# First-batch prologue reworked: all tile preparation, counts and level decisions moved into the first tile

A Trainium2 kernel in raw Bass, reviewed for correctness before it was run.

## The reference

~~~python
import numpy as np
import jax
import jax.numpy as jnp
def _softmax(x, axis=-1):
    return jax.nn.softmax(x, axis=axis)
def _gelu(x):
    return jax.nn.gelu(x, approximate=True)
def _silu(x):
    return jax.nn.silu(x)
def _sigmoid(x):
    return jax.nn.sigmoid(x)
def _layernorm(x, axis=-1, eps=1e-05):
    m = jnp.mean(x, axis=axis, keepdims=True)
    v = jnp.var(x, axis=axis, keepdims=True)
    return (x - m) / jnp.sqrt(v + eps)
def _scatter_add(tgt, idx, src, axis=0):
    return tgt.at[idx].add(src)
def _segment_sum(src, seg, n):
    return jax.ops.segment_sum(src, seg, n)
kernel_name = 'mk_adj_resnorm_d1_adj_r2_5afd79'
def setup_inputs(seed: int=0):
    np.random.seed(seed)
    _w = jnp.asarray
    def _rec_inputs():
        import jax
        import jax.numpy as jnp
        _gk = jax.random.key(seed)
        x = -0.0005146 + 1 * jax.random.normal(jax.random.fold_in(_gk, 1), (8, 1024, 128), jnp.float32)
        _w = (1.0 + jnp.arange(1024, dtype=jnp.float32)) ** (-0.5)
        _w = _w / _w.mean()
        _pij = jnp.clip(0.0078125 * _w[:, None] * _w[None, :], 0.0, 1.0)
        _a = jax.random.uniform(jax.random.fold_in(_gk, 2), (8, 1024, 1024)) < _pij
        adj = _a.astype(jnp.int32)
        return (x, adj)
    x, adj = _rec_inputs()
    def _L0_gnn_setup():
        import jax, jax.numpy as jnp
        import numpy as np
        B, N, C, OUT, S = (4, 1024, 128, 128, 25)
        DENSITY = 0.008
        key = jax.random.key(seed)
        kA, kX, kW = jax.random.split(key, 3)
        A = jax.random.bernoulli(kA, DENSITY, (B, N, N)).astype(jnp.int32)
        X = jax.random.normal(kX, (B, N, C), dtype=jnp.float32)
        W = jax.random.normal(kW, (2 * C, OUT), dtype=jnp.float32) * np.float32(1.0 / np.sqrt(2 * C))
        b = jnp.zeros((OUT,), dtype=jnp.float32)
        return {'A': A, 'X': X, 'W': W, 'b': b}
    _L0_gnn_all = _L0_gnn_setup()
    _L0_gnn_in = {k: v for k, v in _L0_gnn_all.items() if k in ('W', 'b')}
    del _L0_gnn_all
    return {'x': x, 'adj': adj, 'L0_gnn_W': _L0_gnn_in['W'], 'L0_gnn_b': _L0_gnn_in['b']}
def reference(x, adj, L0_gnn_W, L0_gnn_b):
    import jax
    import jax.numpy as jnp
    def _L0_gnn_ref(A, X, W, b):
        import jax, jax.numpy as jnp
        import numpy as np
        B, N, C, OUT, S = (4, 1024, 128, 128, 25)
        DENSITY = 0.008
        mask = A != 0
        neg_inf = jnp.float32(-jnp.inf)
        pri = -jnp.arange(N, dtype=jnp.float32)
        scores = jnp.where(mask, pri, neg_inf)
        vals, idx = jax.lax.top_k(scores, S)
        valid = vals > neg_inf
        feats = jax.vmap(lambda x, i: x[i])(X, idx)
        feats = jnp.where(valid[..., None], feats, neg_inf)
        agg = feats.max(axis=2)
        degree = mask.sum(axis=-1)
        agg = jnp.where((degree <= S)[..., None], jnp.maximum(agg, 0.0), agg)
        h = jnp.concatenate([X, agg], axis=-1)
        out = jax.nn.relu(jnp.einsum('bnf,fo->bno', h, W) + b)
        return out
    x = _layernorm(x + _L0_gnn_ref(adj, x, L0_gnn_W, L0_gnn_b), axis=-1)
    return x
_drawn_inputs = setup_inputs
def setup_inputs(seed=0):
    import zlib
    import numpy as np
    out = dict(_drawn_inputs(seed))
    spreads = {'L0_gnn_b': (0.0, 0.1)}
    factors = {}
    for name, (base, spread) in spreads.items():
        noise = np.random.default_rng([zlib.crc32(name.encode()), seed]).standard_normal(out[name].shape)
        drawn = base * np.exp(spread * noise) if base else spread * noise
        out[name] = jnp.asarray(drawn.astype(out[name].dtype))
    for name, factor in factors.items():
        out[name] = (out[name] * factor).astype(out[name].dtype)
    return out
~~~

## The kernel before

This version passed the check below.

Parts that the change does not touch are left out, as marked.

~~~python
import concourse.bass as bass
from concourse import mybir
from contextlib import ExitStack
F32 = mybir.dt.float32
BF16 = mybir.dt.bfloat16
I32 = mybir.dt.int32
U32 = mybir.dt.uint32
ALU = mybir.AluOpType
ACT = mybir.ActivationFunctionType
AX = mybir.AxisListType
P = 128
K = 25
EPS = 1e-5
BIG = 3.0e38
MARK = 256
RANKS8 = 8
ROUNDS = -(-(K + 1) // RANKS8)
LAST_STEP = 2 * ROUNDS
BANK = 4
PARTS = 3
BANKS = 2
BUFFERS = 3
FRONT = 7
DEPTHS = {1: (12, 7, 6, 6, 6, 5, 5, 5),
# ... lines 25 to 27 left out
DEEPER = 2
TURNS = {1: 0, 3: 1}
LOW = 6
HIGH_BLOCKS = 2
ACT_RANKS = 2
SHARED = {1: (((0, 11), (3, 5), (4, 6), (5, 5), (7, 5)), ((0, 12), (1, 7), (3, 6), (4, 5), (6, 5))),
# ... lines 34 to 36 left out
SHARES = max(len(shared) for shared in SHARED.values())
# ... lines 38 to 65 left out
def build(nc, x, adj, W, b, out):
    B, N, C = x.shape
    NT = N // P
    MT = NT - 1
    MAIN = B * MT
    EXTRA = NT * DEEPER // (2 * BANK)
    LEVELS = 2
    VIOLS = NT + 1 + SHARES
    GROUPS = {s: groups(DEPTHS[s], SHARED[s]) for s in range(1, NT)}
    COUNT = {s: len(GROUPS[s]) for s in range(1, NT)}
    FIRST = {s: sum(COUNT[t] for t in range(1, s)) for s in range(1, NT)}
    BATCH_GROUPS = sum(COUNT.values())
    MAX_GROUPS = max(COUNT.values())
    HOTS = {s: DEPTHS[s][0] - ACT_RANKS for s in DEPTHS}
    RANKS = max(d[0] for d in DEPTHS.values())
    assert FRONT == MT
    SLOTS = {s: [max(n + place for kb, r, n, place in group) for group in GROUPS[s]] for s in GROUPS}
# ... lines 83 to 86 left out
    KINDS = [[t for t in DEPTHS if DEPTHS[t] == d] for d in sorted(set(DEPTHS.values()), reverse=True)]
# ... lines 88 to 90 left out
    ALIKE = [(min(alike), max(alike)) for alike in ([t for t in SHARED if SHARED[t] == SHARED[a]] for a in (1, 2, 4))]
    REACHES = 1 + sum(len(slot) for a, z in ALIKE for slot in SHARED[a])
    TABLES = 8 + sum(len(runs(DEPTHS[kind[0]])) for kind in KINDS)
# ... lines 94 to 98 left out
    with ctx:
        def sb(name, shape, dt):
            return ctx.enter_context(nc.sbuf_tensor(name, shape, dt))
        def psum(name, shape, dt):
            return ctx.enter_context(nc.psum_tensor(name, shape, dt))
        def sem(name):
            return ctx.enter_context(nc.semaphore(name))
# ... lines 106 to 132 left out
        V = sb("V", [P, 2, MT, NT, P], BF16)
# ... lines 134 to 172 left out
        NV = LEVELS * MT * VIOLS
# ... lines 174 to 233 left out
        s_ft = sem("redo_transposed")
        def pos(i, q, s):
            return 2 * MT * i + MT * q + (s - 1)
        def par(q, s):
            return (MT * q + s - 1) % 2
        def nth(i, q, s):
            return MT * i + (MT * q + s - 1) // 2 + 1
        def pair_no(i, q, s, p):
            return 2 * BATCH_GROUPS * i + BATCH_GROUPS * q + FIRST[s] + p
        def hot_no(i, q, s, r):
            each = sum(HOTS.values())
            return 2 * each * i + each * q + sum(HOTS[t] for t in range(1, s)) + r - ACT_RANKS
        def ranks_needed(s, p):
            return max(r + n for kb, r, n, place in GROUPS[s][p])
        def slots_of(q, s, p):
            return pairs[(BATCH_GROUPS * q + FIRST[s] + p) % BUFFERS][:, 0:SLOTS[s][p]]
        PLACES = [(BATCH_GROUPS * q + FIRST[s] + p) % BUFFERS for q in range(2) for s in range(1, NT) for p in range(COUNT[s])]
        def since_last_use(q, s, p):
            g = BATCH_GROUPS * q + FIRST[s] + p
            return next(k for k in range(1, len(PLACES)) if PLACES[g - k] == PLACES[g])
        def picked_two_before(i, q, s):
            return pair_no(i, q, s - 1, 0) if s > 1 else pair_no(i, q, 1, 0) - COUNT[MT]
        def ahead(i, q, s, k):
            t = s - 1 + k
            b = q + t // MT
            i, q, s = i + b // 2, b % 2, t % MT + 1
            return None if isinstance(i, int) and 2 * i + q >= B else (i, q, s)
        def to_prepare(i, q, s):
            if is_first(i, q):
                return [(0, n // MT, n % MT + 1) for n in (2 * s - 1, 2 * s) if n < 2 * MT]
            t = ahead(i, q, s, FRONT)
            return [t] if t else []
        def levels_at(i, q, s):
            return ({1: (1, 2), 3: (3, 5), 4: (6, MT)} if is_first(i, q) else {1: (1, MT)}).get(s)
        def level_pass(i, q, s):
            return {1: 1, 3: 2, 4: 3}[s] if is_first(i, q) else 2 * i + q + 3
        SEQUENCE = [*range(1, MT), 0, MT]
        ORDER = {t: SEQUENCE.index(t) for t in range(NT)}
        def run(eng, step):
            step(0, 0, False)
            step(0, 1, False)
            with eng.Fori(1, B // 2 - 1) as i:
                step(i, 0, False)
                step(i, 1, False)
            step(B // 2 - 1, 0, False)
            step(B // 2 - 1, 1, True)
        def following(i, q):
            return (i, 1) if q == 0 else (i + 1, 0)
        def preceding(i, q):
            return (i, 0) if q == 1 else (i - 1, 1)
        def is_first(i, q):
            return isinstance(i, int) and i == 0 and q == 0
        block = ctx.enter_context(nc.Block())
        @block.sync
        def _(sp):
# ... lines 289 to 294 left out
            def transpose_mask(i, q, s):
                n = pos(i, q, s)
                sp.wait_ge(s_mask, n + 1)
                sp.nop(nofuse=True)
# ... lines 299 to 312 left out
            def step(i, q, last):
                ni, nq = following(i, q)
                for s in range(1, NT):
                    for t in to_prepare(i, q, s):
                        to_load, to_turn = ahead(*t, 3), ahead(*t, 1)
                        if to_load:
                            sp.wait_ge(s_mask, pos(*to_load) - 1)
                            load_adj(*to_load)
                        if to_turn:
# ... lines 322 to 350 left out
        def _(pool):
            pool.memset(ident[:, :], 0.0).then_inc(s_ptab, 1)
            pool.memset(iota_work[:, :], 1.0).then_inc(s_ptab, 1)
            pool.iota(falling[:, :], [[-1, N]], base=N, channel_multiplier=0,
                      allow_small_or_imprecise_dtypes=True).then_inc(s_falling, 1)
            pool.memset(ones_row[:, :], 1.0).then_inc(s_tab, 1)
            pool.memset(ones_bf[:, :], 1.0).then_inc(s_tab, 1)
# ... lines 358 to 370 left out
            pool.iota(row_base[:, :], [[N, B]], base=N, channel_multiplier=0,
                      allow_small_or_imprecise_dtypes=True).then_inc(s_tab, 1)
            for kind in KINDS:
                depths = DEPTHS[kind[0]]
# ... lines 375 to 377 left out
            pool.wait_ge(s_tab, TABLES - 1)
            pool.tensor_scalar(depth_tab[:, 1], depth_tab[:, 0], float(DEEPER), None, ALU.add).then_inc(s_tab, 1)
            redone = pool.alloc_register("redone")
            pool.reg_mov(redone, 0)
# ... lines 382 to 388 left out
            def split_low(i, q):
                wait(s_mid, 2 * i + q + 1)
                for t in range(NT):
                    pool.tensor_tensor(x_part[:, q, 2, t], x_rest[:, t], x_part[:, q, 1, t], ALU.subtract
                                       ).then_inc(s_split, 1)
            def gather(w, signal, ks):
                for k in ks:
# ... lines 396 to 398 left out
            GATHER = -(-K // 5)
# ... lines 400 to 406 left out
            def redo(i, q, s):
                m = pos(i, q, s)
                if levels_at(i, q, s):
                    wait(s_level, level_pass(i, q, s))
                lv = pool.value_load(level[0:1, q, s - 1:s], min_val=0, max_val=LEVELS)
                with pool.If(lv == LEVELS):
# ... lines 413 to 425 left out
            def residual(i, q, t):
                n = NT * (2 * i + q) + ORDER[t]
                wait(s_relu, n + 1)
                pool.tensor_tensor(y_sb[:, q, t], relu_sb[:, ORDER[t] % 2], x_sb[:, q, t], ALU.add).then_inc(s_y, 1)
            def step(i, q, last):
                ni, nq = following(i, q)
# ... lines 432 to 447 left out
            def split_bias():
                wait(s_bias, 16 * PARTS)
                hi, mid, low = (bias_part[:, k] for k in range(PARTS))
                pool.tensor_scalar(hi, bias[:, :], 0.0, None, ALU.add).then_inc(s_bstep, 1)
                pool.wait_ge(s_bstep, 1)
                pool.tensor_tensor(bias_rest[:, :], bias[:, :], hi, ALU.subtract).then_inc(s_bstep, 1)
                pool.wait_ge(s_bstep, 2)
                pool.tensor_scalar(mid, bias_rest[:, :], 0.0, None, ALU.add).then_inc(s_bstep, 1)
                pool.wait_ge(s_bstep, 3)
                pool.tensor_tensor(low, bias_rest[:, :], mid, ALU.subtract).then_inc(s_bstep, 1)
# ... lines 458 to 476 left out
        def _(act):
            def make_mask(i, q, s):
                n = pos(i, q, s)
                early = isinstance(n, int) and n < 2
# ... lines 481 to 483 left out
                nc.scalar.activation(mask[:, par(q, s)], adj_sb[:, par(q, s)].bitcast(U32), ACT.Sign).then_inc(s_mask, 1)
            def copy_V(i, q, s, h):
                n = pos(i, q, s)
                act.wait_ge(s_Vp, 2 * n + h + 1)
                if not (isinstance(n, int) and n < 2 * MT):
                    act.wait_ge(s_agg, n - 2 * MT + 1)
                nc.scalar.activation(V[:, q, s - 1, 4 * h:4 * h + 4], p_V[:, :].rearrange("p (b i) -> p b i", i=P),
                                     ACT.Copy).then_inc(s_V, 1)
            def copy_xt(i, q, h):
                act.wait_ge(s_xt, 2 * (2 * i + q) + h + 1)
# ... lines 494 to 496 left out
                nc.scalar.activation(xt_sb[:, q, 4 * h:4 * h + 4], p_V[:, :].rearrange("p (b i) -> p b i", i=P),
                                     ACT.Copy).then_inc(s_xtc, 1)
            def split_high(i, q):
                act.wait_ge(s_x[q], 16 * (i + 1))
# ... lines 501 to 506 left out
            def first_rank(i, q, s):
                m = pos(i, q, s)
                act.wait_ge(s_V, 2 * m + 2)
                if not (isinstance(m, int) and m < 2):
                    act.wait_ge(s_pair, picked_two_before(i, q, s))
                nc.scalar.activation(hot[:, par(q, s), 0], V[:, q, s - 1], ACT.Relu, bias=first_bias[:, 0:1],
                                     scale=-1.0).then_inc(s_hot1, 1)
            def second_distance(i, q, s):
                m = pos(i, q, s)
                if not (isinstance(m, int) and m == 0):
                    act.wait_ge(s_hot2, m)
                nc.scalar.activation(distance[:, :, :], V[:, q, s - 1], ACT.Square, bias=second_bias[:, 0:1]
                                     ).then_inc(s_distance, 1)
            def second_rank(i, q, s):
                m = pos(i, q, s)
                act.wait_ge(s_distance, m + 1)
                nc.scalar.activation(hot[:, par(q, s), 1], distance[:, :, :], ACT.Relu, bias=one[:, 0:1],
                                     scale=-1.0).then_inc(s_hot2, 1)
            def relu(i, q, t):
                n = NT * (2 * i + q) + ORDER[t]
                if t == 0:
                    act.wait_ge(s_out0, 2 * i + q + 1)
                else:
                    act.wait_ge(s_out, pos(i, q, t) + 1)
                if not (isinstance(n, int) and n < 2):
                    act.wait_ge(s_y, n - 1)
                nc.scalar.activation(relu_sb[:, ORDER[t] % 2], p_out, ACT.Relu).then_inc(s_relu, 1)
            def step(i, q, last):
                ni, nq = following(i, q)
                pi, pq = preceding(i, q)
                for s in range(1, NT):
                    m = pos(i, q, s)
                    nxt = ahead(i, q, s, 1)
                    a, b = (to_prepare(i, q, s) + [None, None])[:2]
                    early = is_first(i, q) and s == 1
                    if early:
                        copy_V(*a, 0)
                        copy_V(*a, 1)
                    if nxt:
                        first_rank(*nxt)
                        second_distance(*nxt)
                    if s == 1 and not is_first(i, q):
                        relu(pi, pq, 0)
                    if s == 2 and not is_first(i, q):
                        relu(pi, pq, MT)
                    if a and not early:
                        copy_V(*a, 0)
                    if nxt:
                        second_rank(*nxt)
                    if b and not early:
                        copy_V(*a, 1)
                    if a and ahead(*a, 2):
                        make_mask(*ahead(*a, 2))
                    if s in TURNS:
                        copy_xt(i, q, TURNS[s])
                    if s == MT:
                        act.wait_ge(s_agg0t, 2 * i + q + 1)
                        nc.scalar.activation(agg0_t[:, :], p_xt, ACT.Copy).then_inc(s_agg0c, 1)
                    if not is_first(i, q):
                        before = 2 * i + q - 1
                        if s in (2, 3):
                            means(before, pq, range(4 * (s - 2), 4 * (s - 1)))
                        if s in (4, 5):
                            squares(before, pq, range(4 * (s - 4), 4 * (s - 3)))
                        if s == 5:
                            deviation(before, pq)
                    if b:
                        copy_V(*b, 0)
                        copy_V(*b, 1)
                        make_mask(*ahead(*b, 2))
                    elif a:
                        copy_V(*a, 1)
                    if s > 1:
                        relu(i, q, s - 1)
                    if s in (6, 7) and not is_first(i, q):
                        normalise(2 * i + q - 1, pq, range(4 * (s - 6), 4 * (s - 5)))
                    if last and s == MT - 1:
                        means(B - 1, 1, range(0, 4))
                    if last and s == MT:
                        squares(B - 1, 1, range(0, 4))
                    if s == 3 and not last:
                        split_high(ni, nq)
# ... lines 589 to 621 left out
            act.wait_ge(s_Vp, 1)
            nc.scalar.activation(V[:, 0, 0, 0:BANK], pairs[1][:, 0:BANK], ACT.Copy).then_inc(s_V, 1)
            act.wait_ge(s_tab, TABLES)
            first_rank(0, 0, 1)
# ... lines 626 to 638 left out
        def _(dve):
            def one_hots(i, q, s, ranks):
                u = par(q, s)
                m = pos(i, q, s)
                for r in ranks:
                    if r == ACT_RANKS:
                        if not (isinstance(m, int) and m < 2):
                            dve.wait_ge(s_pair, picked_two_before(i, q, s))
                        dve.wait_ge(s_V, 2 * m + 2)
                    blocks = sum(d > r for d in DEPTHS[s])
                    dst = hot[:, u, r, 0:blocks] if r < LOW else hot_high[:, u, r - LOW, 0:blocks]
# ... lines 650 to 661 left out
            def extra_reduce(i, q, s):
                for p in range(EXTRA):
                    dve.wait_ge(s_xpair, EXTRA * pos(i, q, s) + p + 1)
                    dve.tensor_reduce(more[:, :, p], pairs[p][:, 0:2 * BANK]
                                      .rearrange("f k i -> f i k"), AX.X, ALU.max).then_inc(s_xused, 1)
# ... lines 667 to 669 left out
            def step_written(batch, st):
                if st > 0:
                    dve.wait_ge(s_ex, LAST_STEP * batch + st)
            def extraction(w, batch, steps, bp, drained=True):
                def after_last(st):
                    if drained:
                        dve.drain()
                for st in steps:
# ... lines 678 to 688 left out
                    else:
# ... lines 690 to 700 left out
                        dve.scalar_tensor_tensor(out=g_idx[w][:, :], in0=pick[:, :], scalar=-1.0,
                                                 in1=row_base[:, bass.ds(batch, 1)].to_broadcast([P, K]),
                                                 op0=ALU.mult, op1=ALU.add
                                                 ).then_inc(s_idx0 if w == 0 else s_fidx, 1)
                        continue
                    if w == 0:
                        ins.then_inc(s_ex, 1)
            def gathered_max(w, bp, signal, steps):
                feat = g_feat[w]
                for st in steps:
# ... lines 711 to 717 left out
                    elif st == 4:
                        dve.tensor_tensor(g_max[w][:, :], feat[:, 0], feat[:, 1], ALU.max
                                          ).then_inc(s_g0max if w == 0 else s_fstep, 1)
                    else:
                        dve.tensor_scalar(g_agg[w][:, :], g_max[w][:, :], g_bound[w][:, bp, 0:1],
                                          g_bound[w][:, bp, 1:2], ALU.max, ALU.mult).then_inc(signal, 1)
            def redo(i, q, s):
                m = pos(i, q, s)
                dve.wait_ge(s_fadj, m + 1)
                extraction(1, 2 * i + q, range(LAST_STEP + 1), 0)
                dve.wait_ge(s_fg, m + 1)
                gathered_max(1, 0, s_fagg, range(6))
                dve.wait_ge(s_ft, m + 1)
                for p in range(COUNT[s]):
                    last = dve.tensor_copy(part[:, par(q, s), :, p], p_xt)
                last.then_inc(s_xdone, 1)
            def merge(i, q, s):
                m = pos(i, q, s)
                dve.wait_ge(s_used, pair_no(i, q, s, COUNT[s]))
                dve.wait_ge(s_xdone, m + 1)
                dve.tensor_reduce(agg_t[:, par(q, s)], part[:, par(q, s), :, 0:COUNT[s]], AX.X,
                                  ALU.max).then_inc(s_agg, 1)
            def count_violations(i, q, s):
                a, z = levels_at(i, q, s)
                tiles, cells = slice(a - 1, z), slice((a - 1) * NT, z * NT)
                dve.wait_ge(s_cnt, MT * (2 * i + q) + z)
                if not is_first(i, q):
                    dve.wait_ge(s_relu, NT * (2 * i + q) - 1)
                elif s > 1:
                    dve.wait_ge(s_relu, s - 2)
                cnt = p_cnt.rearrange("p (o t b) -> p o t b", o=1, b=NT)
                if is_first(i, q):
                    dve.wait_ge(s_reach, REACHES)
                dve.tensor_tensor(reached[:, :, cells], p_cnt[:, cells].rearrange("p (o c) -> p o c", o=1)
                                  .to_broadcast([P, SHARES, (z - a + 1) * NT]), reach_tab[:, :, cells], ALU.is_ge)
                for lv in range(LEVELS):
                    dve.tensor_tensor(viol[:, lv, tiles, 0:NT], cnt[:, 0, tiles], depth_tab[:, lv, tiles], ALU.is_gt)
                dve.tensor_reduce(degree[:, tiles], cnt[:, 0, tiles], AX.X, ALU.add)
                dve.drain()
                dve.tensor_reduce(sharing[:, :, tiles], reached[:, :, cells].rearrange("p j (t b) -> p j t b", b=NT), AX.X, ALU.add)
                dve.drain()
                dve.tensor_scalar(viol[:, 1, tiles, NT + 1:].rearrange("p t j -> p j t"), sharing[:, :, tiles], 1.5, None, ALU.is_gt)
                for lv in range(LEVELS):
                    last = dve.tensor_scalar(viol[:, lv, tiles, NT], degree[:, tiles], float(K), None, ALU.is_gt)
                last.then_inc(s_viol, 1)
            def set_levels(i, q, s):
                a, z = levels_at(i, q, s)
                dve.wait_ge(s_vp, level_pass(i, q, s))
                dve.tensor_reduce(vsum[:, :, :], p_viol.rearrange("p (l t b) -> p l t b", l=LEVELS, b=VIOLS),
                                  AX.X, ALU.add)
                dve.drain()
                dve.tensor_scalar(vsum[:, :, :], vsum[:, :, :], 1.0, None, ALU.min)
                dve.drain()
                dve.scalar_tensor_tensor(out=level[:, q, a - 1:z], in0=vsum[:, 1, a - 1:z], scalar=float(LEVELS), in1=vsum[:, 0, a - 1:z],
                                         op0=ALU.mult, op1=ALU.max).then_inc(s_level, 1)
            def affine(q, count, a=0, z=NT):
                dve.wait_ge(s_std, count)
                dve.reciprocal(rstd[:, q, a:z], std[:, q, a:z])
                dve.drain()
                dve.tensor_tensor(shift[:, q, a:z], mean_neg[:, q, a:z], rstd[:, q, a:z], ALU.mult
                                  ).then_inc(s_affine, 1)
            GATHERED = {(6, 0): (0,), (6, 1): (1,), (6, 2): (2, 3), (7, 0): (4, 5)}
            EXTRACT = {1: {4: 0}, 2: {1: 1, 4: 2}, 3: {3: 3}, 4: {3: 4}, 5: {1: 5, 3: 6}, 6: {}, 7: {1: 7, 3: 8}}
            FIRST_EXTRACT = {1: {}, 2: {2: 0}, 3: {0: 1, 2: 2}, 4: {0: 3, 2: 4}, 5: {0: 5, 2: 6}, 6: {}, 7: {1: 7, 2: 8}}
            FIRST_STEPS = {(1, 0): 3, (1, 1): 4, (1, 2): 5, (1, 3): 6, (1, 4): 7, (2, 0): 8}
            def step(i, q, last):
                ni, nq = following(i, q)
                pi, pq = preceding(i, q)
                begin = is_first(i, q)
                for s in range(1, NT):
                    m = pos(i, q, s)
                    nxt = (i, q, s + 1) if s < MT else None if last else (ni, nq, 1)
                    steps = {} if last else FIRST_EXTRACT[s] if begin else EXTRACT[s]
                    gaps = COUNT[s] - 1
                    for p in range(COUNT[s]):
                        if p in steps:
                            step_written(2 * i + q + 1, steps[p])
                        reduce_group(i, q, s, p)
                        if p == 0:
                            if s > 1:
                                merge(i, q, s - 1)
                            elif not begin:
                                merge(pi, pq, MT)
                        if levels_at(i, q, s) and p == 1:
                            count_violations(i, q, s)
                        if p == (COUNT[s] - 1 if levels_at(i, q, s) else 1):
                            lv = load_level(i, q, s)
                        if (s, p) in GATHERED:
                            if GATHERED[s, p][0] == 0:
                                dve.wait_ge(s_g0, 16 * K * (2 * i + q + 1))
                            gathered_max(0, q, s_agg0, GATHERED[s, p])
                        late = 2 if begin and s == 1 else 0
                        if late <= p < gaps and nxt:
                            one_hots(*nxt, range(ACT_RANKS + (p - late) * HOTS[nxt[2]] // (gaps - late),
                                                 ACT_RANKS + (p - late + 1) * HOTS[nxt[2]] // (gaps - late)))
                        if levels_at(i, q, s) and p == (COUNT[s] - 2 if s == 1 else 1):
                            set_levels(i, q, s)
                        if begin and (s, p) in FIRST_STEPS:
                            step_written(0, FIRST_STEPS[s, p])
                            extraction(0, 0, (FIRST_STEPS[s, p],), 0, False)
                        if p in steps:
                            if steps[p] == 0:
                                dve.wait_ge(s_ex, LAST_STEP * (2 * i + q + 1))
                                dve.wait_ge(s_adj0, 16 * (2 * i + q + 2))
                            extraction(0, 2 * i + q + 1, (steps[p],), nq, False)
                        if p == 0 and s == 6 and not begin:
                            affine(pq, 2 * i + q)
                    with dve.If(lv > 0):
# ... lines 826 to 840 left out
            def load_level(i, q, s):
                if levels_at(i, q, s):
                    dve.wait_ge(s_level, level_pass(i, q, s))
                    dve.nop(nofuse=True)
                return dve.value_load(level[0:1, q, s - 1:s], min_val=0, max_val=LEVELS)
# ... lines 846 to 853 left out
            dve.wait_ge(s_Vp, 2)
            dve.tensor_copy(V[:, 0, 0, BANK:2 * BANK], pairs[1][:, BANK:2 * BANK]).then_inc(s_V, 1)
            dve.wait_ge(s_mid, 1)
            dve.tensor_tensor(x_part[:, 0, 2], x_rest[:, :, :], x_part[:, 0, 1], ALU.subtract).then_inc(s_split, NT)
            one_hots(0, 0, 1, range(ACT_RANKS, DEPTHS[1][0]))
            dve.wait_ge(s_tab, TABLES)
            run(dve, step)
            merge(B // 2 - 1, 1, MT)
            for part_no, (a, z) in enumerate(((0, MT), (MT, NT))):
                affine(1, B + part_no, a, z)
                dve.drain()
# ... lines 865 to 867 left out
        @block.tensor
        def _(pe):
            def rank_product(i, q, s, h):
                n = pos(i, q, s)
                if h == 0:
                    pe.wait_ge(s_mT[par(q, s)], 16 * nth(i, q, s))
                pe.wait_ge(s_V, 2 * n + h)
                pe.matmul(p_V[:, :], rank_bf[:, :], maskT[:, par(q, s), h * N // 2:(h + 1) * N // 2],
                          start=True, stop=True).then_inc(s_Vp, 1)
            def count(i, q, s):
                n = pos(i, q, s)
                if s == 1 and not (isinstance(n, int) and n < 1):
                    pe.wait_ge(s_viol, 2 * i + q + 2)
                pe.wait_ge(s_mT[par(q, s)], 16 * nth(i, q, s))
                for kb in range(NT):
                    c = (s - 1) * NT + kb
                    last = pe.matmul(p_cnt[:, c:c + 1], maskT[:, par(q, s), kb * P:(kb + 1) * P], ones_bf[:, :],
                                     start=True, stop=True)
                last.then_inc(s_cnt, 1)
            def pick(dst, q, kb, one_hot, signal=None, first=True, final=True):
                for part_no in range(PARTS):
                    last = pe.matmul(dst, x_part[:, q, part_no, kb], one_hot, start=(first and part_no == 0),
                                     stop=(final and part_no == PARTS - 1))
                if signal is not None:
                    last.then_inc(signal, 1)
            def pick_group(i, q, s, p):
                m = pos(i, q, s)
                u = par(q, s)
                start = isinstance(m, int) and m == 0
# ... lines 897 to 900 left out
                if start and p == 1:
                    pe.wait_ge(s_V, 2)
                elif not (start and p < BUFFERS):
                    pe.wait_ge(s_used, pair_no(i, q, s, p) - since_last_use(q, s, p) + 1)
                pieces = GROUPS[s][p]
                for k, (kb, r, n, place) in enumerate(pieces):
                    one_hot = hot[:, u, r:r + n, kb] if r < LOW else hot_high[:, u, r - LOW:r - LOW + n, kb]
                    pick(slots_of(q, s, p)[:, place:place + n], q, kb, one_hot, s_pair if k == len(pieces) - 1 else None,
                         first=k == 0 or pieces[k - 1][3] != place,
                         final=k == len(pieces) - 1 or pieces[k + 1][3] != place)
            def extra_level(i, q, s):
                pe.wait_ge(s_hotx, pos(i, q, s) + 1)
                each = NT // EXTRA
                for p in range(EXTRA):
                    pe.wait_ge(s_used, pair_no(i, q, s, COUNT[s]))
                    dst = pairs[p][:, 0:2 * BANK].rearrange("f (k r) i -> f k r i", r=DEEPER)
                    for j in range(each):
                        kb = each * p + j
                        pick(dst[:, j], q, kb, hotx[:, :, kb], s_xpair if j == each - 1 else None)
            def turn_features(i, q, h):
                for t in range(4 * h, 4 * h + 4):
                    for part_no in range(PARTS):
# ... lines 923 to 925 left out
            def linear(xt, agg, signal):
                pe.matmul(p_out, xt, w_sb[:, 0], start=True, stop=False)
                pe.matmul(p_out, agg, w_sb[:, 1], start=False, stop=False)
                pe.matmul(p_out, ones_row[:, :], bias_bf[:, :], start=False, stop=True).then_inc(signal, 1)
            def out_free(i, q, order):
                if not (isinstance(i, int) and i == 0 and q == 0 and order <= 0):
                    pe.wait_ge(s_relu, NT * (2 * i + q) + order)
            def linear_main(i, q, s):
                m = pos(i, q, s)
                out_free(i, q, ORDER[s])
                pe.wait_ge(s_xtc, 2 * (2 * i + q) + s // 4 + 1)
                pe.wait_ge(s_agg, m + 1)
                linear(xt_sb[:, q, s], agg_t[:, par(q, s)], s_out)
            def violations(i, q, s):
                pe.wait_ge(s_viol, level_pass(i, q, s))
                pe.matmul(p_viol, ones_bf[:, :], viol[:, :, :, :].rearrange("p l t b -> p (l t b)"), start=True, stop=True).then_inc(s_vp, 1)
            def step(i, q, last):
                pi, pq = preceding(i, q)
                begin = is_first(i, q)
                for s in range(1, NT):
                    m = pos(i, q, s)
                    a, b = (to_prepare(i, q, s) + [None, None])[:2]
                    copied = 2 * pos(*a) + 2 if a else 2 * MAIN
                    levels_now = levels_at(i, q, s) and s > 1
                    if s == 1:
                        pe.wait_ge(s_split, NT * (2 * i + q + 1))
                    pick_group(i, q, s, 0)
                    if a:
                        rank_product(*a, 0)
                    pick_group(i, q, s, 1)
                    if b:
                        rank_product(*a, 1)
                    if a and (begin or s > 1) and not levels_now:
                        out_free(i, q, ORDER[s - 1] if s > 1 else 0)
                        count(*a)
                    pick_group(i, q, s, 2)
                    if levels_now:
                        violations(i, q, s)
                        pe.wait_ge(s_level, level_pass(i, q, s))
                        pe.nop(nofuse=True)
                        out_free(i, q, ORDER[s - 1])
                        count(*a)
                    if begin and s == 2:
                        pe.wait_ge(s_const, 16)
                        pe.wait_ge(s_bstep, 9)
                    if s > 1:
                        linear_main(i, q, s - 1)
                    if s in (*TURNS, MT):
                        pe.wait_ge(s_V, copied - 1 if a and not b else copied)
                    if s in TURNS:
                        turn_features(i, q, TURNS[s])
                    if s == MT:
                        pe.wait_ge(s_agg0, 2 * i + q + 1)
                        pe.transpose(p_xt, g_agg[0][:, :], ident[:, :]).then_inc(s_agg0t, 1)
                    if COUNT[s] > 3:
                        pick_group(i, q, s, 3)
                    if s in TURNS:
                        pe.wait_ge(s_xtc, 2 * (2 * i + q) + TURNS[s] + 1)
                    if s == MT:
                        pe.wait_ge(s_agg0c, 2 * i + q + 1)
                    if s == 1:
                        violations(i, q, s)
                    if a:
                        rank_product(*(b or a), 0 if b else 1)
                    for p in range(4, COUNT[s]):
                        pick_group(i, q, s, p)
                    if b:
                        rank_product(*b, 1)
                    if s == 1:
                        pe.wait_ge(s_level, level_pass(i, q, s))
                        if not begin:
                            out_free(i, q, -1)
                            if a:
                                count(*a)
                            linear_main(pi, pq, MT)
                        pe.nop(nofuse=True)
                    if b:
                        out_free(i, q, ORDER[s])
                        count(*b)
                    if s == MT:
                        out_free(i, q, ORDER[0])
                        linear(xt_sb[:, q, 0], agg0_t[:, :], s_out0)
                    lv = pe.value_load(level[0:1, q, s - 1:s], min_val=0, max_val=LEVELS)
                    with pe.If(lv > 0):
                        with pe.If(lv < LEVELS):
                            extra_level(i, q, s)
                            pe.wait_ge(s_xused, EXTRA * (m + 1))
                            pe.sem_inc(s_ft, 1)
                        with pe.Else():
                            pe.sem_inc(s_xpair, EXTRA)
                            pe.wait_ge(s_fagg, m + 1)
                            pe.wait_ge(s_V, copied)
                            pe.transpose(p_xt, g_agg[1][:, :], ident[:, :]).then_inc(s_ft, 1)
                            pe.wait_ge(s_xdone, m + 1)
                    with pe.Else():
# ... lines 1021 to 1025 left out
            for h in range(2):
                pe.matmul(pairs[1][:, BANK * h:BANK * (h + 1)], rank_bf[:, :], maskT[:, par(0, 1), h * N // 2:(h + 1) * N // 2],
                          start=True, stop=True).then_inc(s_Vp, 1)
            count(0, 0, 1)
            run(pe, step)
            linear_main(B // 2 - 1, 1, MT)
def kernel(x, adj, L0_gnn_W, L0_gnn_b):
# ... lines 1033 to 1037 left out
    for name, a in (("x", x), ("adj", adj), ("W", L0_gnn_W), ("b", L0_gnn_b)):
        a = np.ascontiguousarray(a)
        arrays["in_" + name] = a
        args.append(nc.dram_tensor("in_" + name, a.shape, mybir.dt.from_np(a.dtype), kind="ExternalInput").ap())
    out = nc.dram_tensor("out", x.shape, F32, kind="ExternalOutput").ap()
# ... lines 1043 to 1046 left out
~~~

## The change

The change removes the first batch's special schedule, in which two tiles were prepared per step and repair levels were set in three passes. The first tile now prepares the seven tiles ahead of it, and one level pass covers the whole batch, as in every other batch. On TensorE a new `first_tile` interleaves the first tile's rank groups with rank products and counts of the coming tiles. Later steps then need only one path, always `FRONT` tiles ahead, and the repair branch becomes a helper.

~~~diff
--- before.py
+++ after.py
@@ -258,16 +258,16 @@
             b = q + t // MT
             i, q, s = i + b // 2, b % 2, t % MT + 1
             return None if isinstance(i, int) and 2 * i + q >= B else (i, q, s)
         def to_prepare(i, q, s):
-            if is_first(i, q):
-                return [(0, n // MT, n % MT + 1) for n in (2 * s - 1, 2 * s) if n < 2 * MT]
+            if is_first(i, q) and s == 1:
+                return [ahead(0, 0, 1, n) for n in range(1, FRONT + 1)]
             t = ahead(i, q, s, FRONT)
             return [t] if t else []
         def levels_at(i, q, s):
-            return ({1: (1, 2), 3: (3, 5), 4: (6, MT)} if is_first(i, q) else {1: (1, MT)}).get(s)
+            return (1, MT) if s == 1 else None
         def level_pass(i, q, s):
-            return {1: 1, 3: 2, 4: 3}[s] if is_first(i, q) else 2 * i + q + 3
+            return 2 * i + q + 1
         SEQUENCE = [*range(1, MT), 0, MT]
         ORDER = {t: SEQUENCE.index(t) for t in range(NT)}
         def run(eng, step):
             step(0, 0, False)
@@ -536,26 +536,31 @@
                 pi, pq = preceding(i, q)
                 for s in range(1, NT):
                     m = pos(i, q, s)
                     nxt = ahead(i, q, s, 1)
-                    a, b = (to_prepare(i, q, s) + [None, None])[:2]
                     early = is_first(i, q) and s == 1
+                    a = None if early else (to_prepare(i, q, s) + [None])[0]
                     if early:
-                        copy_V(*a, 0)
-                        copy_V(*a, 1)
+                        for t in to_prepare(i, q, s)[:2]:
+                            copy_V(*t, 0)
+                            copy_V(*t, 1)
+                            make_mask(*ahead(*t, 2))
                     if nxt:
                         first_rank(*nxt)
                         second_distance(*nxt)
                     if s == 1 and not is_first(i, q):
                         relu(pi, pq, 0)
                     if s == 2 and not is_first(i, q):
                         relu(pi, pq, MT)
-                    if a and not early:
+                    if a:
                         copy_V(*a, 0)
                     if nxt:
                         second_rank(*nxt)
-                    if b and not early:
-                        copy_V(*a, 1)
+                    if early:
+                        t = to_prepare(i, q, s)[2]
+                        copy_V(*t, 0)
+                        copy_V(*t, 1)
+                        make_mask(*ahead(*t, 2))
                     if a and ahead(*a, 2):
                         make_mask(*ahead(*a, 2))
                     if s in TURNS:
                         copy_xt(i, q, TURNS[s])
@@ -569,12 +574,13 @@
                         if s in (4, 5):
                             squares(before, pq, range(4 * (s - 4), 4 * (s - 3)))
                         if s == 5:
                             deviation(before, pq)
-                    if b:
-                        copy_V(*b, 0)
-                        copy_V(*b, 1)
-                        make_mask(*ahead(*b, 2))
+                    if early:
+                        for t in to_prepare(i, q, s)[3:]:
+                            copy_V(*t, 0)
+                            copy_V(*t, 1)
+                            make_mask(*ahead(*t, 2))
                     elif a:
                         copy_V(*a, 1)
                     if s > 1:
                         relu(i, q, s - 1)
@@ -742,10 +748,8 @@
                 tiles, cells = slice(a - 1, z), slice((a - 1) * NT, z * NT)
                 dve.wait_ge(s_cnt, MT * (2 * i + q) + z)
                 if not is_first(i, q):
                     dve.wait_ge(s_relu, NT * (2 * i + q) - 1)
-                elif s > 1:
-                    dve.wait_ge(s_relu, s - 2)
                 cnt = p_cnt.rearrange("p (o t b) -> p o t b", o=1, b=NT)
                 if is_first(i, q):
                     dve.wait_ge(s_reach, REACHES)
                 dve.tensor_tensor(reached[:, :, cells], p_cnt[:, cells].rearrange("p (o c) -> p o c", o=1)
@@ -777,9 +781,9 @@
                 dve.tensor_tensor(shift[:, q, a:z], mean_neg[:, q, a:z], rstd[:, q, a:z], ALU.mult
                                   ).then_inc(s_affine, 1)
             GATHERED = {(6, 0): (0,), (6, 1): (1,), (6, 2): (2, 3), (7, 0): (4, 5)}
             EXTRACT = {1: {4: 0}, 2: {1: 1, 4: 2}, 3: {3: 3}, 4: {3: 4}, 5: {1: 5, 3: 6}, 6: {}, 7: {1: 7, 3: 8}}
-            FIRST_EXTRACT = {1: {}, 2: {2: 0}, 3: {0: 1, 2: 2}, 4: {0: 3, 2: 4}, 5: {0: 5, 2: 6}, 6: {}, 7: {1: 7, 2: 8}}
+            FIRST_EXTRACT = {1: {}, 2: {1: 0, 3: 1}, 3: {1: 2, 3: 3}, 4: {2: 4}, 5: {0: 5, 2: 6}, 6: {}, 7: {1: 7, 2: 8}}
             FIRST_STEPS = {(1, 0): 3, (1, 1): 4, (1, 2): 5, (1, 3): 6, (1, 4): 7, (2, 0): 8}
             def step(i, q, last):
                 ni, nq = following(i, q)
                 pi, pq = preceding(i, q)
@@ -805,9 +809,9 @@
                         if (s, p) in GATHERED:
                             if GATHERED[s, p][0] == 0:
                                 dve.wait_ge(s_g0, 16 * K * (2 * i + q + 1))
                             gathered_max(0, q, s_agg0, GATHERED[s, p])
-                        late = 2 if begin and s == 1 else 0
+                        late = 1 if begin and s == 1 else 0
                         if late <= p < gaps and nxt:
                             one_hots(*nxt, range(ACT_RANKS + (p - late) * HOTS[nxt[2]] // (gaps - late),
                                                  ACT_RANKS + (p - late + 1) * HOTS[nxt[2]] // (gaps - late)))
                         if levels_at(i, q, s) and p == (COUNT[s] - 2 if s == 1 else 1):
@@ -876,9 +880,9 @@
                           start=True, stop=True).then_inc(s_Vp, 1)
             def count(i, q, s):
                 n = pos(i, q, s)
                 if s == 1 and not (isinstance(n, int) and n < 1):
-                    pe.wait_ge(s_viol, 2 * i + q + 2)
+                    pe.wait_ge(s_viol, 2 * i + q)
                 pe.wait_ge(s_mT[par(q, s)], 16 * nth(i, q, s))
                 for kb in range(NT):
                     c = (s - 1) * NT + kb
                     last = pe.matmul(p_cnt[:, c:c + 1], maskT[:, par(q, s), kb * P:(kb + 1) * P], ones_bf[:, :],
@@ -938,41 +942,56 @@
                 linear(xt_sb[:, q, s], agg_t[:, par(q, s)], s_out)
             def violations(i, q, s):
                 pe.wait_ge(s_viol, level_pass(i, q, s))
                 pe.matmul(p_viol, ones_bf[:, :], viol[:, :, :, :].rearrange("p l t b -> p (l t b)"), start=True, stop=True).then_inc(s_vp, 1)
+            def first_tile(i, q, s):
+                pe.wait_ge(s_split, NT)
+                for p, t in enumerate(to_prepare(i, q, s)[:MT - 1]):
+                    if p < COUNT[s]:
+                        pick_group(i, q, s, p)
+                    rank_product(*t, 0)
+                    rank_product(*t, 1)
+                    count(*t)
+                    if p == 2:
+                        pe.wait_ge(s_V, 2 * pos(*t) + 2)
+                        turn_features(i, q, TURNS[s])
+                        pe.wait_ge(s_xtc, TURNS[s] + 1)
+                violations(i, q, s)
+                t = ahead(i, q, s, FRONT)
+                rank_product(*t, 0)
+                rank_product(*t, 1)
+                pe.wait_ge(s_level, level_pass(i, q, s))
+                count(*t)
+                pe.nop(nofuse=True)
+                repair(i, q, s, 2 * pos(*t) + 2)
             def step(i, q, last):
                 pi, pq = preceding(i, q)
                 begin = is_first(i, q)
                 for s in range(1, NT):
                     m = pos(i, q, s)
-                    a, b = (to_prepare(i, q, s) + [None, None])[:2]
-                    copied = 2 * pos(*a) + 2 if a else 2 * MAIN
-                    levels_now = levels_at(i, q, s) and s > 1
+                    early = begin and s == 1
+                    to_rank = ahead(i, q, s, FRONT)
+                    copied = 2 * pos(*to_rank) + 2 if to_rank else 2 * MAIN
                     if s == 1:
                         pe.wait_ge(s_split, NT * (2 * i + q + 1))
+                    if early:
+                        first_tile(i, q, s)
+                        continue
                     pick_group(i, q, s, 0)
-                    if a:
-                        rank_product(*a, 0)
+                    if to_rank:
+                        rank_product(*to_rank, 0)
                     pick_group(i, q, s, 1)
-                    if b:
-                        rank_product(*a, 1)
-                    if a and (begin or s > 1) and not levels_now:
-                        out_free(i, q, ORDER[s - 1] if s > 1 else 0)
-                        count(*a)
+                    if s > 1 and to_rank:
+                        out_free(i, q, ORDER[s - 1])
+                        count(*to_rank)
                     pick_group(i, q, s, 2)
-                    if levels_now:
-                        violations(i, q, s)
-                        pe.wait_ge(s_level, level_pass(i, q, s))
-                        pe.nop(nofuse=True)
-                        out_free(i, q, ORDER[s - 1])
-                        count(*a)
                     if begin and s == 2:
                         pe.wait_ge(s_const, 16)
                         pe.wait_ge(s_bstep, 9)
                     if s > 1:
                         linear_main(i, q, s - 1)
                     if s in (*TURNS, MT):
-                        pe.wait_ge(s_V, copied - 1 if a and not b else copied)
+                        pe.wait_ge(s_V, copied - 1 if to_rank else copied)
                     if s in TURNS:
                         turn_features(i, q, TURNS[s])
                     if s == MT:
                         pe.wait_ge(s_agg0, 2 * i + q + 1)
@@ -984,28 +1003,28 @@
                     if s == MT:
                         pe.wait_ge(s_agg0c, 2 * i + q + 1)
                     if s == 1:
                         violations(i, q, s)
-                    if a:
-                        rank_product(*(b or a), 0 if b else 1)
+                    if to_rank:
+                        rank_product(*to_rank, 1)
                     for p in range(4, COUNT[s]):
                         pick_group(i, q, s, p)
-                    if b:
-                        rank_product(*b, 1)
                     if s == 1:
                         pe.wait_ge(s_level, level_pass(i, q, s))
                         if not begin:
                             out_free(i, q, -1)
-                            if a:
-                                count(*a)
+                        if to_rank:
+                            count(*to_rank)
+                        if not begin:
                             linear_main(pi, pq, MT)
                         pe.nop(nofuse=True)
-                    if b:
-                        out_free(i, q, ORDER[s])
-                        count(*b)
                     if s == MT:
                         out_free(i, q, ORDER[0])
                         linear(xt_sb[:, q, 0], agg0_t[:, :], s_out0)
+                    repair(i, q, s, copied)
+            def repair(i, q, s, copied):
+                m = pos(i, q, s)
+                if True:
                     lv = pe.value_load(level[0:1, q, s - 1:s], min_val=0, max_val=LEVELS)
                     with pe.If(lv > 0):
                         with pe.If(lv < LEVELS):
                             extra_level(i, q, s)
~~~

## The check

The check is the build for the chip, then a run in the instruction-level simulator with its race detector on. The run must end, and the outputs must be finite and agree with the reference within bounds. The ways it can end:

A. it passes
B. a data race: two accesses to the same memory (SBUF, PSUM or DRAM) that nothing orders, a PSUM bank conflict among them
C. a semaphore race: a wait that different increments can meet, or an increment or clear that is not ordered with a wait and can change what the wait sees
D. deadlock or hang: instructions wait on each other for ever, whether the build finds the cycle, the simulator stops, or the run times out
E. NaN or inf turns up in an output or on the way
F. wrong values: finite, but they differ from the reference by more than the check allows
G. a read of memory that was never written or still holds another tile's data, or an access out of bounds
H. the build refuses the kernel: no space, an operand or instruction that the hardware rules do not allow, or a check of the builder such as low-precision accumulation
I. the chip stops the program with an error

## The review, before the run

**Safe: tile lists.** `ahead(0, 0, 1, n)` for n = 1..7 gives positions 1 to 7, the last being (0, 1, 1). Step s = 2 continues with position 8, so none is skipped or repeated. SP loads 4..10 and turns 2..8. ScalarE masks 3..9. This is the old recurrence run earlier.

**Safe: `p_V`.** Each `rank_product` waits for the previous copy with `pe.wait_ge(s_V, 2 * n + h)`. At p == 2 TensorE waits for `s_V` >= 8 before `turn_features`, then for `s_xtc` >= 1. ScalarE runs `copy_xt` between positions 3 and 4, so the orders agree.

**Safe: the bank of `p_cnt`, `p_viol` and `p_out`.** No relu is active in the first tile. DVE reads `p_cnt` only after all counts. Position 7's count follows the wait on `s_level`.

**Safe: level numbering.** `level_pass` = 2i + q + 1 gives 1 for the first batch and one more per batch. `count` for the next batch's first tile waits on `s_viol` >= 2i + q, the previous batch's pass. The later-step waits, `copied - 1` before `turn_features` included, match ScalarE's order.

**Safe: one-hots.** `late = 1` still waits on `s_V` >= 4, and ScalarE makes those copies first.

**Doubtful: the count wait against the pair buffers.** `levels_at(0, 0, 1)` changed from (1, 2) to (1, MT). In `count_violations`, `dve.wait_ge(s_cnt, MT * (2 * i + q) + z)` therefore rises from 2 to 7 in the first tile. The call is still made at `levels_at(i, q, s) and p == 1`, after DVE has reduced only groups 0 and 1.

The number of groups in tile 1 follows from the tables. `DEPTHS[1]` sums to 52. The ten entries of `SHARED[1]` fold into two slots, leaving 42 + 2 = 44 slots. A slot is 128 fp32 columns and `BANK` is 4 slots, which fits the 2 KiB bank in the Trainium skill's page on PSUM. A pair buffer has two banks, so 8 slots. Three such buffers take six of eight banks, so they cannot be wider. 44 slots need at least six groups.

TensorE in `first_tile`, with one count before `run`:
- p = 0, 1, 2: groups 0 to 2 need no `s_used`; counts of positions 1 to 3 bring `s_cnt` to 4.
- p = 3: `pick_group` needs `s_used` >= 3 - 3 + 1 = 1, met by reduce 0; `s_cnt` = 5.
- p = 4: it needs `s_used` >= 2, met by reduce 1; `s_cnt` = 6.
- p = 5: `pick_group(i, q, s, 5)` precedes `count(*t)` for position 6. It needs `s_used` >= 5 - 3 + 1 = 3, which is reduce 2.

DVE reaches reduce 2 only after `count_violations` returns, and that needs `s_cnt` = 7. TensorE produces the seventh count only after group 5. DVE waits at 6 of 7 and TensorE at 2 of 3. `merge` waits for `pair_no(i, q, s, COUNT[s])` on `s_used`, which implies one increment per group, so nothing else should release it.

The old version escaped because its p = 1 call needed two counts, and TensorE finished the second before group 2. Steady batches escape because their counts are made in the previous batch. With five groups, the guard `if p < COUNT[s]` would skip the pick at p = 5 and the cycle would open, but 44 slots do not fit in 40.

**Numerics and build.** No new instruction shape, dtype or engine appears. The helper's late definition is harmless because `run` comes afterwards. The arithmetic is unchanged.

The place that deserves the least trust is the seven-count wait at p == 1 against group 5 in `first_tile`. The remaining doubt is the omitted bodies of `groups` and `reduce_group`.

A 8%, B 3%, C 2%, D 83%, E 0.5%, F 1.5%, G 1%, H 0.5%, I 0.5%.
Forecast: D.

## The result

The version deadlocked.

~~~text
DeadlockException: Deadlock detected!
simulate(): machine quiescent with 42 timeline(s) still parked — deadlock:
  core 0 I-123: parked on SemWait { wait: SyncWait { sync_type: semaphore, id: 116, ant_name: Some("mask_ready"), wait_mode: sem_ge_imm, wait_value: Some(9), wait_reg: None }, receive_overhead_ns: 0 }
  core 0 I-12615: parked on DeviceAcquire { device: Engine { engine: PE, component: WAIT_STAGE }, role: OTHER, parts: DeviceParts { mask: 65535, mode: 0 } }
  core 0 I-12615: parked on SemWait { wait: SyncWait { sync_type: semaphore, id: 127, ant_name: Some("picked_reduced"), wait_mode: sem_ge_imm, wait_value: Some(3), wait_reg: None }, receive_overhead_ns: 29 }
  core 0 I-12616: parked on DeviceAcquire { device: Engine { engine: PE, component: WAIT_STAGE }, role: OTHER, parts: DeviceParts { mask: 65535, mode: 0 } }
  core 0 I-12617: parked on DeviceAcquire { device: Engine { engine: PE, component: WAIT_STAGE }, role: OTHER, parts: DeviceParts { mask: 65535, mode: 0 } }
  core 0 I-12618: parked on DeviceAcquire { device: Engine { engine: PE, component: WAIT_STAGE }, role: OTHER, parts: DeviceParts { mask: 65535, mode: 0 } }
  core 0 I-12619: parked on DeviceAcquire { device: Engine { engine: PE, component: WAIT_STAGE }, role: OTHER, parts: DeviceParts { mask: 65535, mode: 0 } }
  core 0 I-12620: parked on DeviceAcquire { device: Engine { engine: PE, component: WAIT_STAGE }, role: OTHER, parts: DeviceParts { mask: 65535, mode: 0 } }
  core 0 I-12621: parked on DeviceAcquire { device: Engine { engine: PE, component: WAIT_STAGE }, role: OTHER, parts: DeviceParts { mask: 65535, mode: 0 } }
  core 0 I-12622: parked on DeviceAcquire { device: Engine { engine: PE, component: WAIT_STAGE }, role: OTHER, parts: DeviceParts { mask: 65535, mode: 0 } }
  core 0 I-12630: parked on DeviceAcquire { device: Engine { engine: PE, component: WAIT_STAGE }, role: OTHER, parts: Devic
~~~

## The repair

A later version passed the same check. Against the failing version:

~~~diff
--- before.py
+++ after.py
@@ -796,31 +796,34 @@
                     for p in range(COUNT[s]):
                         if p in steps:
                             step_written(2 * i + q + 1, steps[p])
                         reduce_group(i, q, s, p)
                         if p == 0:
                             if s > 1:
                                 merge(i, q, s - 1)
                             elif not begin:
                                 merge(pi, pq, MT)
-                        if levels_at(i, q, s) and p == 1:
+                        early = begin and s == 1
+                        if levels_at(i, q, s) and p == (COUNT[s] - 1 if early else 1):
                             count_violations(i, q, s)
+                            if early:
+                                set_levels(i, q, s)
                         if p == (COUNT[s] - 1 if levels_at(i, q, s) else 1):
                             lv = load_level(i, q, s)
                         if (s, p) in GATHERED:
                             if GATHERED[s, p][0] == 0:
                                 dve.wait_ge(s_g0, 16 * K * (2 * i + q + 1))
                             gathered_max(0, q, s_agg0, GATHERED[s, p])
-                        late = 1 if begin and s == 1 else 0
+                        late = 1 if early else 0
                         if late <= p < gaps and nxt:
                             one_hots(*nxt, range(ACT_RANKS + (p - late) * HOTS[nxt[2]] // (gaps - late),
                                                  ACT_RANKS + (p - late + 1) * HOTS[nxt[2]] // (gaps - late)))
-                        if levels_at(i, q, s) and p == (COUNT[s] - 2 if s == 1 else 1):
+                        if levels_at(i, q, s) and not early and p == COUNT[s] - 2:
                             set_levels(i, q, s)
                         if begin and (s, p) in FIRST_STEPS:
                             step_written(0, FIRST_STEPS[s, p])
                             extraction(0, 0, (FIRST_STEPS[s, p],), 0, False)
                         if p in steps:
                             if steps[p] == 0:
                                 dve.wait_ge(s_ex, LAST_STEP * (2 * i + q + 1))
                                 dve.wait_ge(s_adj0, 16 * (2 * i + q + 2))
                             extraction(0, 2 * i + q + 1, (steps[p],), nq, False)
@@ -1017,19 +1020,19 @@
                         if not begin:
                             linear_main(pi, pq, MT)
                         pe.nop(nofuse=True)
                     if s == MT:
                         out_free(i, q, ORDER[0])
                         linear(xt_sb[:, q, 0], agg0_t[:, :], s_out0)
                     repair(i, q, s, copied)
             def repair(i, q, s, copied):
                 m = pos(i, q, s)
-                if True:
+                for _ in range(1):
                     lv = pe.value_load(level[0:1, q, s - 1:s], min_val=0, max_val=LEVELS)
                     with pe.If(lv > 0):
                         with pe.If(lv < LEVELS):
                             extra_level(i, q, s)
                             pe.wait_ge(s_xused, EXTRA * (m + 1))
                             pe.sem_inc(s_ft, 1)
                         with pe.Else():
                             pe.sem_inc(s_xpair, EXTRA)
                             pe.wait_ge(s_fagg, m + 1)
~~~

## Which parts matter

Each of these was run through the same check:

- only the part of the repair at lines 805 to 807 (from `if levels_at(i, q, s) and p == 1:`) of the failing version: deadlocked, as before
- only the part of the repair at lines 1026 to 1026 (from `if True:`) of the failing version: deadlocked, as before
- the repair without its part at lines 813 to 813 (from `late = 1 if begin and s == 1 else 0`) of the failing version: passed the check
- the repair without its part at lines 817 to 817 (from `if levels_at(i, q, s) and p == (COUNT[s] - 2 if s == 1 else 1):`) of the failing version: deadlocked, as before
- the repair without its part at lines 1026 to 1026 (from `if True:`) of the failing version: passed the check

## Why

**The fault.** Two edits close a cycle between DVE and TensorE in the first tile. `levels_at` now returns `(1, MT)` for every s == 1. In batch 0, `dve.wait_ge(s_cnt, MT * (2 * i + q) + z)` therefore asks for 7 instead of 2. The call still stands under `if levels_at(i, q, s) and p == 1:`. The new `first_tile` makes those counts interleaved with the picks of the same tile.

**Code order on DVE:** reduce group 0, reduce group 1, `count_violations` (needs `s_cnt` >= 7), reduce group 2.

**Code order on TensorE:** one `count` before `run`, then for p = 0..5 a pick, two rank products and a count.
- Groups 0 to 2 skip the wait on `s_used`; group 1 waits for `s_V` >= 2 instead, since `pairs[1]` held the first rank products. Counts at p = 0, 1, 2 bring `s_cnt` to 4.
- Group 3 needs `s_used` >= 3 - 3 + 1 = 1 and group 4 needs 2. Reduces 0 and 1 supply these, and `s_cnt` reaches 6.
- Group 5 needs 5 - 3 + 1 = 3, which is reduce 2. The seventh count comes only after this pick.

So TensorE waits for a reduce that DVE has placed behind its own wait, and DVE waits for a count that TensorE has placed behind its own.

**The message.** TensorE is parked on `picked_reduced` >= 3, the value for group 5. That also shows the first tile has at least six groups. The other line, `mask_ready` >= 9, is downstream. The ninth mask is that of position 8, which ScalarE makes after `copy_V` of position 6. That copy needs the rank product that follows group 5. SP's wait `pos(*to_load) - 1` for position 10 has this value.

**The repair.** Two parts do the work together.
- Lines 805 to 807 move the first tile's `count_violations` to `p == COUNT[s] - 1`, after every reduce, and follow it with `set_levels`. TensorE can then pick group 5 and make the seventh count.
- Line 817 removes the first tile's other `set_levels`, at `p == COUNT[s] - 2`. Left in, that call comes before `count_violations` and waits for `s_vp` >= 1. In the printed code TensorE raises `s_vp` only in `violations`, after `s_viol` >= 1, which the later `count_violations` supplies. That is a second cycle.

The runs agree. Lines 805 to 807 alone deadlock, and so does the repair without line 817. Line 817 alone was not run; it uses the name `early` that the first part defines in this function.

This is a cure: no wait was weakened, only the order of DVE's work changed.

Line 813 only respells the same condition, and `for _ in range(1):` does what `if True:` did. The repair passed without either one, and the line 1026 change alone deadlocked. Dropping both at once was not run.

**Not settled.** The tool text is cut off before any DVE line, so DVE's wait at `s_cnt` is read from the code and supported by the repair. The messages of the partial runs are not shown, so the second cycle is also read from code order. The increment of `s_used` lies in lines left out.

## On a chip

The kernel would hang on a chip too: DVE runs its queue in order and TensorE keeps its matmuls in program order, so the two waits block each other whatever the timing. This rests on the code's order and on the Trainium skill's page on debugging hangs, which lists unsatisfiable semaphore waits as a cause; no chip run is shown.

## The review in hindsight

The review was right in letter and in place. The deciding step was to write out TensorE's picks and counts for p = 0 to 5 beside DVE's reduces, ending in "DVE waits at 6 of 7 and TensorE at 2 of 3". The tool's `wait_value: Some(3)` on `picked_reduced` is the number it predicted for group 5.

The group count was the hinge, since five groups would have opened the cycle. The bodies of `groups` and `reduce_group` were left out, so the review derived at least six groups from 44 slots and 8 slots per buffer, and inferred one `s_used` increment per group from the wait in `merge`. The run confirms a group 5.

It also checked why the old version and the steady batches escape, which separates this fault from a general one. No real flaw shows in it. It did not say what a fix that moves `count_violations` to `p == COUNT[s] - 1` must also move, the `set_levels` call at `COUNT[s] - 2`, but that lies outside the forecast.

## What to carry to other kernels

When a pass is widened to cover more items, recompute the value its wait needs and find where the last increment sits in the producer's order. If the producer must first get a buffer back from the waiting engine, count the buffers against the iterations: here three pair buffers and two finished reduces stopped the sixth pick.
When a call is moved to break such a cycle, check the calls that consume its result, and move those that would now come before it. Moving `count_violations` while leaving the earlier `set_levels` in place still deadlocked.
